# A change to a kernel

A Trainium2 kernel in raw Bass. Each change is traced through the code before it is run; then its result is given, and at the end why.

## The inputs

From the reference program:

~~~python
kernel_name = 'mk_cond_resid_d4_seqx_r4_0da226'
~~~

The reference program's inputs, by name, type and shape:

~~~text
x: float32 [2, 1024, 256]
cond_64: float32 [2, 64]
fside_16xSxS_0: float32 [16, 1024, 1024]
mask_BxS_bf1: bool [2, 1024]
mask_BxS_bk0: bool [2, 1024]
L0_cond_g_norm: float32 [256]
L0_cond_Wq: float32 [256, 1024]
L0_cond_Wkv: float32 [256, 128]
L0_cond_q_scale: float32 [64]
L0_cond_k_scale: float32 [64]
L0_cond_null_attn_bias: float32 [16]
L0_cond_w0: float32 [1, 256]
L0_cond_b0: float32 [256]
L0_cond_g0: float32 [256]
L0_cond_w1: float32 [256, 256]
L0_cond_b1: float32 [256]
L0_cond_g1: float32 [256]
L0_cond_w2: float32 [256, 16]
L0_cond_b2: float32 [16]
L0_cond_Wout: float32 [1024, 256]
L0_cond_g_out: float32 [256]
L1_cond_g_in: float32 [256]
L1_cond_null_attn_bias: float32 [16]
L1_cond_Wq: float32 [256, 1024]
L1_cond_Wkv: float32 [256, 128]
L1_cond_Wo: float32 [1024, 256]
L1_cond_g_out: float32 [256]
L2_cond_wt: float32 [8, 256]
L2_cond_wg: float32 [8, 64]
L2_cond_w_gate: float32 [8, 256, 128]
L2_cond_w_up: float32 [8, 256, 128]
L2_cond_w_down: float32 [8, 128, 256]
L2_cond_sw_gate: float32 [256, 256]
L2_cond_sw_up: float32 [256, 256]
L2_cond_sw_down: float32 [256, 256]
L3_cond_wt: float32 [8, 256]
L3_cond_wg: float32 [8, 64]
L3_cond_w_gate: float32 [8, 256, 128]
L3_cond_w_up: float32 [8, 256, 128]
L3_cond_w_down: float32 [8, 128, 256]
L3_cond_sw_gate: float32 [256, 256]
L3_cond_sw_up: float32 [256, 256]
L3_cond_sw_down: float32 [256, 256]
~~~

## The kernel

This version passes the check below. Parts that the changes do not touch are left out, as marked.

~~~python
import concourse.bass as bass
from concourse import mybir
from contextlib import ExitStack
F32 = mybir.dt.float32
F16 = mybir.dt.float16
I32 = mybir.dt.int32
U8 = mybir.dt.uint8
ALU = mybir.AluOpType
ACT = mybir.ActivationFunctionType
AX = mybir.AxisListType.X
P = 128
B, S, D = 2, 1024, 256
H, DH = 16, 64
INNER = H * DH
TILES = S // P
KC = D // P
HU = 4
HG = H // HU
UNITS = HG * B
STEPS = 2 * TILES
UW = HU * DH
E, M = 8, 128
SM = 256
G = 64
CHUNK = 4
CHUNKS = B * TILES // CHUNK
EB = E + SM // M
WS = 256.0
BIG = 60000.0
NEG = -1.0e30
EPS = 1e-5
TAB = S + P
class Plan:
    def __init__(self):
        self.steps = STEPS * UNITS * HU
        self.groups = []
        self.first_group = []
        for n in range(self.steps):
            self.first_group.append(len(self.groups))
            nk = self.tile(n) + 1
            for j in range(0, nk, 4):
                self.groups.append((n, j, min(4, nk - j)))
        self.first_group.append(len(self.groups))
    def tile(self, n):
        return (n // (UNITS * HU)) % TILES
    def layer(self, n):
        return n // (UNITS * HU * TILES)
    def unit(self, n):
        return n // HU
    def of(self, n):
        return range(self.first_group[n], self.first_group[n + 1])
    def at(self, n):
        return list(self.of(n)) if 0 <= n < self.steps else []
    def groups_done(self, n):
        return self.first_group[n + 1]
def model(nc, a, out):
    plan = Plan()
    N = plan.steps
    ctx = ExitStack()
    with ctx:
        def sb(name, shape, dt=F32):
            return ctx.enter_context(nc.sbuf_tensor(name, shape, dt))
        def pb(name, shape):
            return ctx.enter_context(nc.psum_tensor(name, shape, F32))
        def sem(name):
            return ctx.enter_context(nc.semaphore(name))
        table = nc.dram_tensor("rel_table", (H, P, TAB + P), F32).ap()
        x = sb("x", [P, B * TILES, D])
        bias = sb("bias", [P, 2, HU, S])
        moe_w = sb("moe_w", [P, 7680])
        wq = [sb(f"wq{i}", [P, 2, KC, INNER], F16) for i in range(2)]
        wkv = [sb(f"wkv{i}", [P, 2, KC, 2 * DH], F16) for i in range(2)]
        wo = [sb(f"wo{i}", [P, 2, INNER // P, D], F16) for i in range(2)]
        stage = sb("stage", [P, 2, 2048])
        k_a = [sb(f"k_a{i}", [P, B, S], F16) for i in range(2)]
        k_b = [sb(f"k_b{i}", [P, B, S], F16) for i in range(2)]
# ... lines 77 to 83 left out
        xt = sb("xt", [P, 2, 2, B, KC, P], F16)
        xn = sb("xn", [P, B, D])
# ... lines 86 to 106 left out
        ot_hi = sb("ot_hi", [P, UW], F16)
        ot_lo = sb("ot_lo", [P, UW], F16)
# ... lines 109 to 134 left out
        rel_f = sb("rel_f", [P, TILES])
        r_st = sb("r_st", [P, TILES, 6])
        r_mv = sb("r_mv", [P, TILES, 2])
        r_rs = sb("r_rs", [P, TILES])
        rh = moe_w[:, 0:2048].rearrange("p (k n) -> p k n", k=TILES)
        re = moe_w[:, 2048:4096].rearrange("p (k n) -> p k n", k=TILES)
        rht = moe_w[:, 4096:6144].rearrange("p (c k n) -> p c k n", c=KC, k=TILES)
        rvec = moe_w[:, 6144:7424].rearrange("p (v n) -> p v n", v=5)
        tab = moe_w[0:H, 0:TAB]
        wt_n = sb("wt_n", [E, 2, D])
        wg_n = sb("wg_n", [E, 2, G])
        cond_n = sb("cond_n", [B, G])
        wt_s = sb("wt_s", [P, 2, 2, KC, E], F16)
        wt_f = sb("wt_f", [P, 2, KC, E])
        wg_t = sb("wg_t", [G, 2, E])
        cond_t = sb("cond_t", [G, B])
        cond_b = p_lo[0:G, 0, :].bitcast(F32).rearrange("p (b n) -> p b n", b=B)
        lg_half = sb("lg_half", [P, 2, B, E])
        place = sb("place", [P, E])
# ... lines 154 to 163 left out
        def moe_view(layer, hl, off, n):
            base = 2 * off_base[off]
            size = off_size[off]
            return moe_h[layer][:, base + hl * size: base + hl * size + n]
# ... lines 168 to 175 left out
        aux = pb("aux", [P, 512])
        def heads(t, e):
            return t.rearrange("p (c e q) -> p e c q", e=2, q=P)[:, e]
        def free_banks(n):
            return 0 <= n < N - 4 and all(plan.tile(i) < TILES // 2 for i in range(n + 1, n + 4))
        def banks(n):
            if free_banks(n):
                return sc[1][:, 512:1024] if n % HU == 0 else aux, sc[n % 2][:, 512:1024]
            return aux, aux
        def sems(part, names):
            return {name: sem(part + "_" + name) for name in names.split()}
        setup = sems("setup", """mhalf ident rel kn0 place ones penalty big nss nrinv nkd nt nka nkb
                    mt cb lg lgh stats rstd z tanh h pt t mm tab""")
        s = sems("attn", """scores bias biased probs
                    pt p_hi p_lo pv
                    q_proj q_ss q_nd q_na q_t q_hi q_lo q_dup q_null null
                    x_st x_rs xn xt xt_hi xt_lo kv kv_act kv_r kv_d kv_v k_dup kt k_hi k_lo
                    d_null p_null denom r_den o_null o_raw o_n ot ot_hi ot_lo y y_s y_acc
                    y_st y_rs y_n x_new""")
        f = sems("moe", """xt xt_hi xt_lo logit shifted exp comb gu tenth leaky h h_hi h_lo down y out""")
        job_done = sem("job_done")
        dve_chain = sem("dve_chain")
        pool_chain = sem("pool_chain")
        table_in = [sem(f"table_in{i}") for i in range(HG)]
        table_rest = [sem(f"table_rest{i}") for i in range(HG)]
        s_bias = [sem(f"bias_in{i}") for i in range(2)]
        s_stage = [sem(f"stage_in{i}") for i in range(2)]
        s_in = {name: sem("in_" + name) for name in ("x", "rel", "w1", "w2", "head", "mask", "moe")}
        def bcast(ap, n):
            return bass.AP(ap.tensor, ap.offset, [[0, P], [1, n]])
        def flat(t):
            names_ = {3: "p a b -> p (a b)", 4: "p a b c -> p (a b c)"}
            return t.rearrange(names_[len(t.shape)]) if len(t.shape) > 2 else t
        jobs = []
        for i, pre in ((0, "L0_cond_"), (1, "L1_cond_")):
            w_o = a[pre + ("Wout" if i == 0 else "Wo")]
            jobs.append(([(a[pre + "Wkv"].rearrange("(k p) n -> p k n", p=P), 0, (KC, 2 * DH))],
                         [(flat(wkv[i][:, 0]), flat(wkv[i][:, 1]), 0, 256)], i, 2 * DH))
            jobs.append(([(a[pre + "Wq"].rearrange("(k p) n -> p k n", p=P), 0, (KC, INNER))],
                         [(flat(wq[i][:, 0]), flat(wq[i][:, 1]), 0, 2048)], i, INNER))
# ... lines 216 to 218 left out
            def ends(name):
                return moe_view(i, 0, name, sizes[name]), moe_view(i, 1, name, sizes[name])
# ... lines 221 to 231 left out
        PIECE = 256
        pieces = []
        job_end = []
# ... lines 235 to 247 left out
        def kv_acts(T):
            return 5 * min(T + 1, TILES) + 3 * max(0, T + 1 - TILES)
        def load_at(jn):
            return 4 * (jn - 3) + 1 + (TILES * HG // 2 if jn >= 6 else 0)
        def y_adds(u):
            T, at_ = divmod(u, UNITS)
            return T * (UNITS - B) + max(0, at_ - B + 1)
        def load_job(eng, jn):
            if jn >= 2:
                eng.wait_ge(job_done, job_end[jn - 2])
            for src, at_, (c, n_) in jobs[jn][0]:
                eng.dma_start(stage[:, jn % 2, at_:at_ + c * n_].rearrange("p (c n) -> p c n", c=c),
                              src).then_inc(s_stage[jn % 2], 16)
        def write_table(eng, hg, last):
            j0, j1 = (S - P, TAB) if last else (0, S - P)
            dst = bass.AP(table.tensor, hg * HU * P * (TAB + P) + j0,
                          [[P * (TAB + P), HU], [TAB + P + 1, P], [1, j1 - j0]])
            eng.dma_start(dst, tab[hg * HU:(hg + 1) * HU, j0:j1].unsqueeze(1).to_broadcast([HU, P, j1 - j0]))\
                .then_inc((table_in if last else table_rest)[hg], 16)
        def load_bias(eng, g):
            step, hg = g // HG, g % HG
            layer, t = step // TILES, step % TILES
            w = P * (t + 1)
            if g >= 2:
                eng.wait_ge(s["biased"], UNITS // HG * HU * (g - 1))
            if layer == 0:
                if step == 0:
                    eng.wait_ge(table_in[hg], 16)
                if step == 1:
                    eng.wait_ge(table_rest[hg], 16)
                src = table[hg * HU:(hg + 1) * HU, :, (TILES - 1 - t) * P + P - 1:TILES * P + P - 1]\
                    .rearrange("h p j -> p h j")
            else:
                src = a["fside_16xSxS_0"][hg * HU:(hg + 1) * HU, t * P:(t + 1) * P, 0:w]\
                    .rearrange("h p j -> p h j")
            eng.dma_start(bias[:, g % 2, :, 0:w], src).then_inc(s_bias[g % 2], 16)
        HEAD_LOADS = 13
        NU = N // HU
        U0 = NU // 2
        STEP_N = UNITS * HU
        FIRST, LAST = -20, N + 8
        TABLE_AT = {-17: 4, -15: 5, -14: 6, -10: 7, -8: 8}
        block = ctx.enter_context(nc.Block())
        @block.sync
        def _(sp):
            load_job(sp, 0)
            load_job(sp, 1)
            sp.dma_start(w1_sb[:, :, :], a["L0_cond_w1"].rearrange("(k p) n -> p k n", p=P)).then_inc(s_in["w1"], 16)
            sp.dma_start(w2_sb[:, :, :], a["L0_cond_w2"].rearrange("(k p) n -> p k n", p=P)).then_inc(s_in["w2"], 16)
            sp.dma_start(b2_sb[:, :], a["L0_cond_b2"].rearrange("(h a) -> h a", a=1)).then_inc(s_in["w2"], 16)
            load_job(sp, 2)
            sp.wait_ge(setup["tab"], 3)
            write_table(sp, 0, True)
            load_bias(sp, 0)
            for hg in range(1, HG):
                write_table(sp, hg, True)
            load_bias(sp, 1)
            write_table(sp, 0, False)
            n_jobs = 3
            for g in range(2, STEPS * HG):
                load_bias(sp, g)
                if g - 1 < HG:
                    write_table(sp, g - 1, False)
                if n_jobs < 10 and g == load_at(n_jobs) + 1:
                    load_job(sp, n_jobs)
                    n_jobs += 1
            for jn in range(n_jobs, len(jobs)):
                load_job(sp, jn)
            for ch in range(CHUNKS):
                sp.wait_ge(f["y"], CHUNK * EB * (CHUNKS + ch + 1))
                bt, t0 = divmod(ch * CHUNK, TILES)
                sp.dma_start(out[bt, t0 * P:(t0 + CHUNK) * P, :].rearrange("(t p) n -> p t n", p=P),
                             x[:, ch * CHUNK:(ch + 1) * CHUNK, :]).then_inc(f["out"], 16)
            sp.wait_ge(f["out"], 16 * CHUNKS)
        @block.gpsimd
        def _(pool):
            gp = nc.gpsimd
            chain = [0]
            def link(ins):
                chain[0] += 1
                ins.then_inc(pool_chain, 1)
                pool.wait_ge(pool_chain, chain[0])
# ... lines 330 to 339 left out
            def rel_rstd(r):
                pool.wait_ge(setup["stats"], r + 1)
                link(gp.tensor_scalar(r_rs[:, :], r_mv[:, :, 1], EPS, 0.0, ALU.add, ALU.add))
                gp.tensor_tensor(r_rs[:, :], r_rs[:, :], mhalf[:, 0:TILES], ALU.pow).then_inc(setup["rstd"], 1)
# ... lines 344 to 353 left out
            def piece(n):
                jn, hi, lo, at_, w, gain, gc = pieces[n]
                pool.wait_ge(s_stage[jn % 2], stage_value[jn])
                src = stage[:, jn % 2, at_:at_ + w]
                if gain is None:
                    link(gp.tensor_scalar(src, src, WS, 1.0, ALU.mult, ALU.mult))
                else:
                    link(gp.tensor_scalar(src, src, g_in[gain][:, gc:gc + 1], WS, ALU.mult, ALU.mult))
                link(gp.tensor_copy(hi, src))
                gp.tensor_tensor(lo, src, hi, ALU.subtract).then_inc(job_done, 1)
            split = [0]
            def split_to(n):
                while split[0] < n:
                    piece(split[0])
                    split[0] += 1
# ... lines 369 to 371 left out
            link(gp.tensor_tensor(null_r[:, :], null_r[:, :], mhalf[:, 0:1], ALU.pow))
            gp.tensor_scalar(null_r[:, :], null_r[:, :], 1e12, 1.0, ALU.min, ALU.mult).then_inc(setup["nrinv"], 1)
            for n in range(FIRST, LAST):
                m, k = divmod(n, HU)
# ... lines 376 to 418 left out
                for T in range(STEPS):
                    n0 = T * STEP_N
                    if n == n0 - 17:
                        pool.wait_ge(s["x_st"], T + 1)
                        link(gp.tensor_scalar(rstd[:, :], mv[:, :, 1], EPS, 0.0, ALU.add, ALU.add))
                        gp.tensor_tensor(rstd[:, :], rstd[:, :], mhalf[:, 0:B], ALU.pow).then_inc(s["x_rs"], 1)
                    if n == n0 - 11 and T < TILES:
                        pool.wait_ge(s["kv_act"], kv_acts(T))
                        link(gp.tensor_tensor(k_r[:, :], k_ss[:, :], mhalf[:, 0:B], ALU.pow))
                        gp.tensor_scalar(k_r[:, :], k_r[:, :], 1e12 / WS, 1.0, ALU.min, ALU.mult)\
                            .then_inc(s["kv_r"], 1)
                    if n == n0 - 9 and T < TILES:
                        pool.wait_ge(s["kv_d"], T + 1)
                        gp.tensor_copy(k_d[:, :, DH:2 * DH], k_d[:, :, 0:DH]).then_inc(s["k_dup"], 1)
                if k == 0 and 2 <= m <= NU + 1 and (m - 2) % UNITS >= B:
                    u = m - 2
# ... lines 435 to 447 left out
                        pool.wait_ge(s["y_n"], p_ + 1)
                        y_t = y_acc[:, bt, :]
                        link(gp.tensor_tensor(y_t, y_t, g_out[T // TILES][:, :], ALU.mult))
                        x_t = x[:, bt * TILES + T % TILES, :]
                        gp.tensor_tensor(x_t, x_t, y_t, ALU.add).then_inc(s["x_new"], 1)
                if n < 0 and split[0] < job_end[2]:
                    split_to(split[0] + 1)
                if k == 1 and job_end[2] <= split[0] < job_end[9] and n >= 2 * HU * load_at(pieces[split[0]][0]):
                    if split[0] == job_end[5]:
                        for hg in range(HG):
                            pool.wait_ge(table_rest[hg], 16)
                    split_to(split[0] + 1)
            split_to(job_end[9])
            pool.wait_ge(s["biased"], N)
            for en in range(2 * CHUNKS * EB):
                if split[0] < len(pieces):
                    split_to(split[0] + 1)
                pool.wait_ge(f["h_hi"], en + 1)
                gp.tensor_tensor(h_lo[:, en % 4, :], h_f[:, en % 2, :], h_hi[:, en % 4, :], ALU.subtract)\
                    .then_inc(f["h_lo"], 1)
        @block.scalar
        def _(act):
# ... lines 470 to 474 left out
            for i, pre in ((0, "L0_cond_"), (1, "L1_cond_")):
                act.dma_start(g_in[i][:, :], a[pre + ("g_norm" if i == 0 else "g_in")].rearrange("(k p) -> p k", p=P),
                              allow_slow_non_contiguous=True).then_inc(s_in["head"], 16)
                act.dma_start(g_out[i][:, :], bcast(a[pre + "g_out"], D)).then_inc(s_in["head"], 16)
                act.dma_start(null_b[i][:, :], bcast(a[pre + "null_attn_bias"], H)).then_inc(s_in["head"], 16)
# ... lines 480 to 490 left out
            def table_stage(p_):
                r, part = divmod(p_, 4)
                if part == 2:
                    act.wait_ge(setup["z"], r + 1)
                    ac.activation(re, rh, ACT.Tanh, scale=0.5).then_inc(setup["tanh"], 1)
                elif part == 3:
                    for kc in range(KC):
                        act.wait_ge(setup["pt"], KC * r + kc + 1)
                        ac.activation(rht[:, kc, :, :].rearrange("p k n -> p (k n)"), sc[kc][:, :], ACT.Copy)\
                            .then_inc(setup["t"], 1)
# ... lines 501 to 505 left out
            for n in range(FIRST, LAST):
# ... lines 507 to 511 left out
                if 0 <= i < N:
                    w = P * (plan.tile(i) + 1)
# ... lines 514 to 522 left out
                if k == 0 and 0 <= m - 2 < NU:
                    u = m - 2
                    act.wait_ge(s["y"], u + 1)
                    if u % UNITS < B:
                        if u >= UNITS:
                            act.wait_ge(s["x_new"], (u // UNITS - 1) * B + u % B + 1)
                        dst = y_acc[:, u % B, :]
                    else:
                        if y_adds(u) >= 2:
                            act.wait_ge(s["y_acc"], y_adds(u) - 1)
                        dst = y_s[:, :]
                    ac.activation(dst, first[:, 0:D], ACT.Copy, scale=1.0 / WS).then_inc(s["y_s"], 1)
                if k == 3 and 0 <= m + 2 < NU:
                    u = m + 2
# ... lines 537 to 543 left out
                    act.wait_ge(s["q_hi"], 2 * (u + 1))
                    ac.activation(q_a[0:DH, u % 2, :], q_b[0:DH, u % 2, :], ACT.Copy).then_inc(s["q_dup"], 1)
                if k == 1 and 0 <= m + 3 < NU:
                    u = m + 3
                    act.wait_ge(s["q_proj"], u + 1)
                    if u < U0:
                        if u >= 1:
# ... lines 551 to 556 left out
                def small():
                    for T in range(STEPS):
                        n0 = T * STEP_N
                        layer, t = divmod(T, TILES)
                        if n == n0 - 15:
                            act.wait_ge(s["xt"], T + 1)
                            if T >= 2:
                                act.wait_ge(s["q_proj"], UNITS * (T - 1))
                            ac.activation(xt[:, T % 2, 0, :, :, :].rearrange("p b c n -> p (b c n)"), second[:, :], ACT.Copy)\
                                .then_inc(s["xt_hi"], 1)
                        if n == n0 - 11:
                            act.wait_ge(s["kv"], T + 1)
                            if T >= 1:
                                act.wait_ge(s["kt"], T)
                            kv_ps = second[:, 0:B * 2 * DH].rearrange("p (b n) -> p b n", b=B)
                            if layer == 0:
                                for bt in range(B):
                                    ac.activation(k_sq[:, bt, :], kv_ps[:, bt, 0:DH], ACT.Square,
                                                  accum_out=k_ss[:, bt:bt + 1]).then_inc(s["kv_act"], 1)
                                    ac.activation(k_d[:, bt, 0:DH], kv_ps[:, bt, 0:DH], ACT.Copy).then_inc(s["kv_act"], 1)
                            else:
                                for i_ in range(2):
                                    ac.activation(k_d[:, :, i_ * DH:(i_ + 1) * DH], kv_ps[:, :, 0:DH], ACT.Copy,
                                                  scale=1.0 / WS).then_inc(s["kv_act"], 1)
                            ac.activation(v_s[layer][:, t::TILES, 0, :], kv_ps[:, :, DH:2 * DH], ACT.Copy, scale=1.0 / WS)\
                                .then_inc(s["kv_act"], 1)
                        if n == n0 - 7:
                            act.wait_ge(s["kt"], T + 1)
                            ac.activation(k_a[layer][:, :, t * P:(t + 1) * P],
                                          second[:, 0:B * P].rearrange("p (b n) -> p b n", b=B), ACT.Copy)\
                                .then_inc(s["k_hi"], 1)
                    if k == 2 and 0 <= m - 1 < NU:
                        u = m - 1
                        act.wait_ge(s["ot"], u + 1)
                        ac.activation(ot_hi[:, :], second[:, 0:UW], ACT.Copy).then_inc(s["ot_hi"], 1)
                now = plan.at(n)
                for j in range(max(1, len(now))):
                    if j < len(now):
                        gi = now[j]
                        nb = plan.groups[gi][2]
                        act.wait_ge(s["pt"], gi + 1)
                        if gi >= 4:
                            act.wait_ge(s["pv"], gi - 3)
                        ac.activation(p_hi[:, gi % 4, 0:nb * P], tp[gi % 2][:, 0:nb * P], ACT.Copy)\
# ... lines 601 to 603 left out
                if k == 3 and 0 <= m < NU:
                    u = m
                    act.wait_ge(s["d_null"], u + 1)
                    if u >= 1:
                        act.wait_ge(s["o_null"], u)
                    ac.activation(p_null[:, :], d_null[:, :], ACT.Exp).then_inc(s["p_null"], 1)
            def x_hi(cn):
                for kc, bank in enumerate((op, aux)):
                    act.wait_ge(f["xt"], KC * cn + kc + 1)
                    if cn >= 2 and kc == 0:
                        act.wait_ge(f["gu"], EB * (cn - 1))
                    ac.activation(mx_hi[:, cn % 2, kc, :], bank[:, :], ACT.Copy).then_inc(f["xt_hi"], 1)
            def gate_exp(cn):
                act.wait_ge(f["shifted"], cn + 1)
                ac.activation(gl[1][:, :, :], gl[0][:, :, :], ACT.Exp).then_inc(f["exp"], 1)
            x_hi(0)
            gate_exp(0)
            for en in range(2 * CHUNKS * EB):
                cn, e = divmod(en, EB)
                act.wait_ge(f["gu"], en + 1)
                if en >= 1:
                    act.wait_ge(f["leaky"], en)
                ac.activation(g_t, sc[en % 2][:, 0:512], ACT.Copy, scale=0.01 / WS).then_inc(f["tenth"], 1)
                act.wait_ge(f["h"], en + 1)
                if en >= 4:
                    act.wait_ge(f["down"], 2 * (en - 3))
                ac.activation(h_hi[:, en % 4, :], h_f[:, en % 2, :], ACT.Copy).then_inc(f["h_hi"], 1)
                if cn + 1 < 2 * CHUNKS and e == 4:
                    x_hi(cn + 1)
# ... lines 633 to 635 left out
        def _(dve):
            ve = nc.vector
            chain = [0]
            def link(ins):
                chain[0] += 1
                ins.then_inc(dve_chain, 1)
                dve.wait_ge(dve_chain, chain[0])
            def table_stage(p_):
                r, part = divmod(p_, 4)
                if r == 2:
                    for i in range(2):
                        dve.wait_ge(setup["mm"], 2 + i)
                        ve.tensor_scalar(tab[:, i * 512:(i + 1) * 512], tp[i][0:H, :], 0.5, b2_sb[:, 0:1],
                                         ALU.mult, ALU.add).then_inc(setup["tab"], 1)
                    ve.memset(tab[:, S:TAB], NEG).then_inc(setup["tab"], 1)
                elif part == 0:
                    if r == 0:
# ... lines 653 to 697 left out
            ve.tensor_tensor(kn_b[0:DH, :], aux[0:DH, 0:2 * P].rearrange("p (l n) -> p l n", l=2)[:, :, 0],
                             kn_a[0:DH, :], ALU.subtract).then_inc(setup["nkb"], 1)
            dve.wait_ge(setup["mt"], 1)
            link(ve.tensor_scalar(wt_f[:, :, :, :].rearrange("p l k e -> p (l k e)"), op[:, 0:32], WS, None, ALU.mult))
# ... lines 702 to 714 left out
            for n in range(FIRST, LAST):
# ... lines 716 to 728 left out
                if 0 <= i < N:
                    w = P * (plan.tile(i) + 1)
# ... lines 731 to 741 left out
                    else:
                        dve.wait_ge(s["bias"], g - TILES * HG + 1)
                    ve.tensor_tensor_reduce(out=biased[:, i % 2, 0:w], in0=sc[i % 2][:, 0:w],
                                            in1=bias[:, g % 2, i % HU, 0:w], scale=-1.0,
# ... lines 746 to 748 left out
                for T in range(STEPS):
# ... lines 750 to 752 left out
                    if n == n0 - 17:
# ... lines 754 to 758 left out
                        for bt in range(B):
                            last = ve.bn_aggr(mv[:, bt, :], st6[:, bt, :])
                        last.then_inc(s["x_st"], 1)
                    if n == n0 - 16:
                        dve.wait_ge(s["x_rs"], T + 1)
                        for bt in range(B):
                            last = ve.tensor_scalar(xn[:, bt, :], x[:, tiles[bt], :], mv[:, bt, 0:1],
                                                    rstd[:, bt:bt + 1], ALU.subtract, ALU.mult)
                        last.then_inc(s["xn"], 1)
                if k == 3 and 0 <= m + 2 < NU:
                    u = m + 2
                    dve.wait_ge(s["q_hi"], 2 * (u + 1))
                    for e in range(2):
                        ve.tensor_tensor(heads(q_a[DH:P, u % 2, :], e),
                                         first[e * DH:(e + 1) * DH, 0:UW].rearrange("p (c q) -> p c q", q=P),
                                         heads(q_b[0:DH, u % 2, :], e), ALU.subtract).then_inc(s["q_lo"], 1)
                def small():
                    for T in range(STEPS):
                        n0 = T * STEP_N
                        layer, t = divmod(T, TILES)
                        if n == n0 - 15:
                            dve.wait_ge(s["xt_hi"], T + 1)
                            ve.tensor_tensor(xt[:, T % 2, 1, :, :, :].rearrange("p b c n -> p (b c n)"), second[:, :],
                                             xt[:, T % 2, 0, :, :, :].rearrange("p b c n -> p (b c n)"), ALU.subtract)\
                                .then_inc(s["xt_lo"], 1)
                        if n == n0 - 11:
                            dve.wait_ge(s["kv_act"], kv_acts(T))
                            kv_ps = second[:, 0:B * 2 * DH].rearrange("p (b n) -> p b n", b=B)
                            ve.scalar_tensor_tensor(v_s[layer][:, t::TILES, 1, :], kv_ps[:, :, DH:2 * DH], 1.0 / WS,
                                                    v_s[layer][:, t::TILES, 0, :], ALU.mult, ALU.subtract)\
                                .then_inc(s["kv_v"], 1)
                        if n == n0 - 7:
                            dve.wait_ge(s["k_hi"], T + 1)
                            cols = slice(t * P, (t + 1) * P)
                            ve.tensor_tensor(k_b[layer][0:DH, :, cols],
                                             second[0:DH, 0:B * P].rearrange("p (b n) -> p b n", b=B),
                                             k_a[layer][0:DH, :, cols], ALU.subtract).then_inc(s["k_lo"], 1)
                    if k == 0 and 0 <= m + 1 < NU:
                        u = m + 1
                        hg = (u % UNITS) // B
                        dve.wait_ge(s["q_null"], u + 1)
                        if u >= 2:
                            dve.wait_ge(s["d_null"], u - 1)
                        ve.scalar_tensor_tensor(neg_null[:, u % 2, :], second[:, 0:HU], -1.0,
                                                null_b[u // U0][:, hg * HU:(hg + 1) * HU], ALU.mult, ALU.subtract)\
                            .then_inc(s["null"], 1)
                    if k == 2 and 0 <= m - 1 < NU:
                        u = m - 1
                        dve.wait_ge(s["ot_hi"], u + 1)
                        ve.tensor_tensor(ot_lo[:, :], second[:, 0:UW], ot_hi[:, :], ALU.subtract).then_inc(s["ot_lo"], 1)
                now = plan.at(n)
                for j in range(max(1, len(now))):
                    if j < len(now):
                        gi = now[j]
                        nb = plan.groups[gi][2]
                        dve.wait_ge(s["p_hi"], gi + 1)
                        ve.tensor_tensor(p_lo[:, gi % 4, 0:nb * P], tp[gi % 2][:, 0:nb * P],
                                         p_hi[:, gi % 4, 0:nb * P], ALU.subtract).then_inc(s["p_lo"], 1)
                    if j == 0:
                        small()
                for T in range(TILES):
                    if n == T * STEP_N - 10:
                        dve.wait_ge(s["kv_r"], T + 1)
                        for bt in range(B):
                            last = ve.scalar_tensor_tensor(k_d[:, bt, 0:DH], k_d[:, bt, 0:DH],
                                                           k_r[:, bt:bt + 1], k_scale[:, :], ALU.mult, ALU.mult)
                        last.then_inc(s["kv_d"], 1)
                for p_ in range(STEPS * B):
                    T, bt = divmod(p_, B)
# ... lines 828 to 832 left out
                    if n == HU * (mu + 2) + 2:
                        dve.wait_ge(s["y_rs"], p_ + 1)
                        ve.tensor_scalar(y_acc[:, bt, :], y_acc[:, bt, :], y_mv[:, 0:1], y_rs[:, 0:1],
                                         ALU.subtract, ALU.mult).then_inc(s["y_n"], 1)
            def x_lo(cn):
                for kc, bank in enumerate((op, aux)):
                    dve.wait_ge(f["xt_hi"], KC * cn + kc + 1)
                    ve.tensor_tensor(mx_lo[:, cn % 2, kc, :], bank[:, :], mx_hi[:, cn % 2, kc, :], ALU.subtract)\
                        .then_inc(f["xt_lo"], 1)
            def over_e(t_):
                return t_[:, :].unsqueeze(2).to_broadcast([P, CHUNK, E])
            def gate_shift(cn):
                layer, ch = divmod(cn, CHUNKS)
                bt = ch * CHUNK // TILES
                dve.wait_ge(f["logit"], cn + 1)
                link(ve.scalar_tensor_tensor(gl[2][:, :, :], aux[:, 0:CHUNK * E].rearrange("p (t e) -> p t e", t=CHUNK),
                                             0.5 / WS, lg_half[:, layer, bt, :].unsqueeze(1).to_broadcast([P, CHUNK, E]),
                                             ALU.mult, ALU.add))
                link(ve.reduce_max(gm[0][:, :], gl[2][:, :, :], AX))
                ve.tensor_tensor(gl[0][:, :, :], gl[2][:, :, :], over_e(gm[0]), ALU.subtract).then_inc(f["shifted"], 1)
            def gate_pick(cn):
                dve.wait_ge(f["exp"], cn + 1)
# ... lines 855 to 913 left out
        def _(pe):
            te = nc.tensor
            def three(out_, l_hi, l_lo, r_hi, r_lo, first, last):
                te.matmul(out_, l_hi, r_hi, start=first, stop=False)
                te.matmul(out_, l_hi, r_lo, start=False, stop=False)
                return te.matmul(out_, l_lo, r_hi, start=False, stop=last)
# ... lines 920 to 965 left out
            def release(b_):
                for sem_, value in free[b_]:
                    pe.wait_ge(sem_, value)
            def take(second_, *after):
                b_ = 2
                if free_banks(slot_n) and (second_ or slot_n % HU == 0):
                    b_ = slot_n % 2 if second_ else 1
                release(b_)
                free[b_] = after
            def pv(gi):
# ... lines 976 to 978 left out
                nk = plan.tile(n) + 1
# ... lines 980 to 982 left out
                if gi == plan.first_group[n] and plan.unit(n) % UNITS == 0 and h == 0:
                    pe.wait_ge(s["kv_v"], plan.unit(n) // UNITS + 1)
                pe.wait_ge(s["p_lo"], gi + 1)
                o_h = op[:, h * DH:(h + 1) * DH]
# ... lines 987 to 994 left out
            for n in range(FIRST, LAST):
# ... lines 996 to 1001 left out
                if 0 <= i < N:
                    layer, t, u = plan.layer(i), plan.tile(i), plan.unit(i)
# ... lines 1004 to 1007 left out
                    if h == 0:
                        pe.wait_ge(s["q_dup"], u + 1)
                        pe.wait_ge(s["q_lo"], 2 * (u + 1))
                        if u % UNITS == 0:
                            pe.wait_ge(s["k_lo"], u // UNITS + 1)
                    if i >= 2:
                        pe.wait_ge(s["biased"], i - 1)
# ... lines 1015 to 1026 left out
                if k == 0 and 0 <= m - 2 < NU:
                    u = m - 2
                    layer, hg = u // U0, (u % UNITS) // B
                    take(False, (s["y_s"], u + 1))
                    pe.wait_ge(s["ot_lo"], u + 1)
                    if u % U0 == 0:
                        pe.wait_ge(job_done, job_end[3 * layer + 2])
                    for cc in range(UW // P):
                        rows_ = hg * (UW // P) + cc
# ... lines 1036 to 1045 left out
                    for c in range(UW // P):
                        last = te.transpose(first[:, c * P:(c + 1) * P], q_n[:, u % 2, c * P:(c + 1) * P], ident[:, :])
                    last.then_inc(s["q_t"], 1)
                if k == 1 and 0 <= m + 3 < NU:
                    u = m + 3
                    layer = u // U0
                    T, hg, bt = u // UNITS, (u % UNITS) // B, u % B
                    take(False, (s["q_na"], u + 1), (s["q_ss"], HU * min(u + 1, U0)))
                    if hg == 0:
                        pe.wait_ge(s["xt_lo"], T + 1)
                        if T % TILES == 0:
                            pe.wait_ge(job_done, job_end[3 * layer + 1])
                    for kc in range(KC):
                        cols = slice(hg * UW, (hg + 1) * UW)
                        last = three(first[:, 0:UW], xt[:, T % 2, 0, bt, kc, :], xt[:, T % 2, 1, bt, kc, :],
                                     wq[layer][:, 0, kc, cols], wq[layer][:, 1, kc, cols],
                                     kc == 0, kc == KC - 1)
                    last.then_inc(s["q_proj"], 1)
                def small():
                    for T in range(STEPS):
                        n0 = T * STEP_N
                        layer, t = divmod(T, TILES)
                        if n == n0 - 15:
                            take(True, (s["xt_lo"], T + 1))
                            pe.wait_ge(s["xn"], T + 1)
                            for bt in range(B):
                                for kc in range(KC):
                                    at_ = (bt * KC + kc) * P
                                    last = te.transpose(second[:, at_:at_ + P], xn[:, bt, kc * P:(kc + 1) * P], ident[:, :])
                            last.then_inc(s["xt"], 1)
                        if n == n0 - 11:
                            take(True, (s["kv_v"], T + 1))
                            pe.wait_ge(s["xt_lo"], T + 1)
                            if t == 0:
                                pe.wait_ge(job_done, job_end[3 * layer])
                            for bt in range(B):
                                for kc in range(KC):
                                    last = three(second[:, bt * 2 * DH:(bt + 1) * 2 * DH],
                                                 xt[:, T % 2, 0, bt, kc, :], xt[:, T % 2, 1, bt, kc, :],
                                                 wkv[layer][:, 0, kc, :], wkv[layer][:, 1, kc, :],
                                                 kc == 0, kc == KC - 1)
                            last.then_inc(s["kv"], 1)
                        if n == n0 - 7:
                            take(True, (s["k_lo"], T + 1))
                            if layer == 0:
                                pe.wait_ge(s["k_dup"], T + 1)
                            for bt in range(B):
                                last = te.transpose(second[:, bt * P:(bt + 1) * P], k_d[:, bt, :], ident[:, :])
                            last.then_inc(s["kt"], 1)
                    if k == 0 and 0 <= m + 1 < NU:
                        u = m + 1
# ... lines 1097 to 1132 left out
            def x_t(cn):
                ch = cn % CHUNKS
                for kc, bank in enumerate((op, aux)):
# ... lines 1136 to 1138 left out
                    else:
                        pe.wait_ge(f["xt_lo"], KC * (cn - 1) + kc + 1)
                        if kc == 1:
                            pe.wait_ge(f["shifted"], cn)
                    if cn >= CHUNKS:
                        pe.wait_ge(f["y"], CHUNK * EB * (cn - CHUNKS + 1))
                    for i_ in range(CHUNK):
                        last = te.transpose(bank[:, i_ * P:(i_ + 1) * P], x[:, ch * CHUNK + i_, kc * P:(kc + 1) * P],
                                            ident[:, :])
                    last.then_inc(f["xt"], 1)
            def logits(cn):
                layer = cn // CHUNKS
                pe.wait_ge(f["xt_lo"], KC * (cn + 1))
                for i_ in range(CHUNK):
                    cols = slice(i_ * P, (i_ + 1) * P)
                    for kc in range(KC):
                        last = three(aux[:, i_ * E:(i_ + 1) * E], mx_hi[:, cn % 2, kc, cols], mx_lo[:, cn % 2, kc, cols],
                                     wt_s[:, layer, 0, kc, :], wt_s[:, layer, 1, kc, :], kc == 0, kc == KC - 1)
                last.then_inc(f["logit"], 1)
            def gate_up(en):
# ... lines 1159 to 1162 left out
                if cn % CHUNKS == 0:
                    pe.wait_ge(job_done, job_end[9 + 4 * layer] if e >= E else job_end[7 + 4 * layer])
                for name, at_ in (("gate", 0), ("up", 512)):
                    for kc in range(KC):
# ... lines 1167 to 1175 left out
            def down(en):
# ... lines 1177 to 1179 left out
                if cn % CHUNKS == 0:
                    pe.wait_ge(job_done, job_end[9 + 4 * layer] if e >= E else job_end[8 + 4 * layer])
                name, c0 = ("down", e * D) if e < E else ("sdown", (e - E) * D)
                size = 2048 if e < E else 512
# ... lines 1184 to 1205 left out
def kernel(**inputs):
# ... lines 1207 to 1211 left out
    for name, value in inputs.items():
# ... lines 1213 to 1216 left out
        aps[name] = nc.dram_tensor("in_" + name, v.shape, mybir.dt.from_np(v.dtype), kind="ExternalInput").ap()
    out = nc.dram_tensor("out", (B, S, D), F32, kind="ExternalOutput").ap()
# ... lines 1219 to 1221 left out
~~~

## The check

Each version is built for the chip and then run in the instruction-level simulator with its race detector on. The run must end, and the outputs must be finite and agree with the reference within bounds. A version can fail by a data race, a semaphore race, a deadlock, NaN or inf, wrong values, a read of memory that it has not written, or a refusal by the build. The simulator fills memory that was never written with NaN and refuses most reads of bytes that still belong to an earlier tile.

## Change 1, to the kernel above

~~~diff
--- before.py
+++ after.py
@@ -64,7 +64,7 @@
             return ctx.enter_context(nc.psum_tensor(name, shape, F32))
         def sem(name):
             return ctx.enter_context(nc.semaphore(name))
-        table = nc.dram_tensor("rel_table", (H, P, TAB + P), F32).ap()
+        table = nc.dram_tensor("rel_table", (H, TAB), F32).ap()
         x = sb("x", [P, B * TILES, D])
         bias = sb("bias", [P, 2, HU, S])
         moe_w = sb("moe_w", [P, 7680])
@@ -141,6 +141,7 @@
         rht = moe_w[:, 4096:6144].rearrange("p (c k n) -> p c k n", c=KC, k=TILES)
         rvec = moe_w[:, 6144:7424].rearrange("p (v n) -> p v n", v=5)
         tab = moe_w[0:H, 0:TAB]
+        xr = moe_w[:, 7168:7680].bitcast(F16).rearrange("p (a b c n) -> p a b c n", a=2, b=B, c=KC)
         wt_n = sb("wt_n", [E, 2, D])
         wg_n = sb("wg_n", [E, 2, G])
         cond_n = sb("cond_n", [B, G])
@@ -189,20 +190,24 @@
         s = sems("attn", """scores bias biased probs
                     pt p_hi p_lo pv
                     q_proj q_ss q_nd q_na q_t q_hi q_lo q_dup q_null null
-                    x_st x_rs xn xt xt_hi xt_lo kv kv_act kv_r kv_d kv_v k_dup kt k_hi k_lo
+                    x_st x_rs xn xt xt_hi xt_lo xr_hi xr_lo kv kv_act kv_r kv_d kv_v k_dup kt k_hi k_lo
                     d_null p_null denom r_den o_null o_raw o_n ot ot_hi ot_lo y y_s y_acc
                     y_st y_rs y_n x_new""")
         f = sems("moe", """xt xt_hi xt_lo logit shifted exp comb gu tenth leaky h h_hi h_lo down y out""")
         job_done = sem("job_done")
         dve_chain = sem("dve_chain")
         pool_chain = sem("pool_chain")
-        table_in = [sem(f"table_in{i}") for i in range(HG)]
-        table_rest = [sem(f"table_rest{i}") for i in range(HG)]
+        table_in = sem("table_in")
         s_bias = [sem(f"bias_in{i}") for i in range(2)]
         s_stage = [sem(f"stage_in{i}") for i in range(2)]
         s_in = {name: sem("in_" + name) for name in ("x", "rel", "w1", "w2", "head", "mask", "moe")}
         def bcast(ap, n):
             return bass.AP(ap.tensor, ap.offset, [[0, P], [1, n]])
+        def turned(t):
+            dims = [list(d) for d in t.ap]
+            step_, n_ = dims[-1]
+            dims[-1] = [-step_, n_]
+            return bass.AP(t.tensor, t.offset + (n_ - 1) * step_, dims)
         def flat(t):
             names_ = {3: "p a b -> p (a b)", 4: "p a b c -> p (a b c)"}
             return t.rearrange(names_[len(t.shape)]) if len(t.shape) > 2 else t
@@ -258,12 +263,9 @@
             for src, at_, (c, n_) in jobs[jn][0]:
                 eng.dma_start(stage[:, jn % 2, at_:at_ + c * n_].rearrange("p (c n) -> p c n", c=c),
                               src).then_inc(s_stage[jn % 2], 16)
-        def write_table(eng, hg, last):
-            j0, j1 = (S - P, TAB) if last else (0, S - P)
-            dst = bass.AP(table.tensor, hg * HU * P * (TAB + P) + j0,
-                          [[P * (TAB + P), HU], [TAB + P + 1, P], [1, j1 - j0]])
-            eng.dma_start(dst, tab[hg * HU:(hg + 1) * HU, j0:j1].unsqueeze(1).to_broadcast([HU, P, j1 - j0]))\
-                .then_inc((table_in if last else table_rest)[hg], 16)
+        def write_table(eng):
+            eng.wait_ge(setup["tab"], 3)
+            eng.dma_start(table[:, :], tab).then_inc(table_in, 16)
         def load_bias(eng, g):
             step, hg = g // HG, g % HG
             layer, t = step // TILES, step % TILES
@@ -271,12 +273,9 @@
             if g >= 2:
                 eng.wait_ge(s["biased"], UNITS // HG * HU * (g - 1))
             if layer == 0:
-                if step == 0:
-                    eng.wait_ge(table_in[hg], 16)
-                if step == 1:
-                    eng.wait_ge(table_rest[hg], 16)
-                src = table[hg * HU:(hg + 1) * HU, :, (TILES - 1 - t) * P + P - 1:TILES * P + P - 1]\
-                    .rearrange("h p j -> p h j")
+                if g == 0:
+                    eng.wait_ge(table_in, 16)
+                src = bass.AP(table.tensor, hg * HU * TAB + (TILES - 1 - t) * P, [[1, P], [TAB, HU], [1, w]])
             else:
                 src = a["fside_16xSxS_0"][hg * HU:(hg + 1) * HU, t * P:(t + 1) * P, 0:w]\
                     .rearrange("h p j -> p h j")
@@ -296,18 +295,12 @@
             sp.dma_start(w2_sb[:, :, :], a["L0_cond_w2"].rearrange("(k p) n -> p k n", p=P)).then_inc(s_in["w2"], 16)
             sp.dma_start(b2_sb[:, :], a["L0_cond_b2"].rearrange("(h a) -> h a", a=1)).then_inc(s_in["w2"], 16)
             load_job(sp, 2)
-            sp.wait_ge(setup["tab"], 3)
-            write_table(sp, 0, True)
+            write_table(sp)
             load_bias(sp, 0)
-            for hg in range(1, HG):
-                write_table(sp, hg, True)
             load_bias(sp, 1)
-            write_table(sp, 0, False)
             n_jobs = 3
             for g in range(2, STEPS * HG):
                 load_bias(sp, g)
-                if g - 1 < HG:
-                    write_table(sp, g - 1, False)
                 if n_jobs < 10 and g == load_at(n_jobs) + 1:
                     load_job(sp, n_jobs)
                     n_jobs += 1
@@ -454,8 +447,9 @@
                     split_to(split[0] + 1)
                 if k == 1 and job_end[2] <= split[0] < job_end[9] and n >= 2 * HU * load_at(pieces[split[0]][0]):
                     if split[0] == job_end[5]:
-                        for hg in range(HG):
-                            pool.wait_ge(table_rest[hg], 16)
+                        pool.wait_ge(table_in, 16)
+                    if split[0] == job_end[8]:
+                        pool.wait_ge(s["q_proj"], U0)
                     split_to(split[0] + 1)
             split_to(job_end[9])
             pool.wait_ge(s["biased"], N)
@@ -564,6 +558,14 @@
                                 act.wait_ge(s["q_proj"], UNITS * (T - 1))
                             ac.activation(xt[:, T % 2, 0, :, :, :].rearrange("p b c n -> p (b c n)"), second[:, :], ACT.Copy)\
                                 .then_inc(s["xt_hi"], 1)
+                            if layer == 0:
+                                if T >= 1:
+                                    act.wait_ge(s["q_proj"], UNITS * T)
+                                else:
+                                    act.wait_ge(setup["z"], 2)
+                                ac.activation(xr[:, 0, :, :, :].rearrange("p b c n -> p (b c) n"),
+                                              turned(second.rearrange("p (c n) -> p c n", n=P)), ACT.Copy)\
+                                    .then_inc(s["xr_hi"], 1)
                         if n == n0 - 11:
                             act.wait_ge(s["kv"], T + 1)
                             if T >= 1:
@@ -588,7 +590,9 @@
                     if k == 2 and 0 <= m - 1 < NU:
                         u = m - 1
                         act.wait_ge(s["ot"], u + 1)
-                        ac.activation(ot_hi[:, :], second[:, 0:UW], ACT.Copy).then_inc(s["ot_hi"], 1)
+                        o_t = second[:, 0:UW].rearrange("p (c q) -> p c q", q=P)
+                        ac.activation(ot_hi[:, :].rearrange("p (c q) -> p c q", q=P), turned(o_t) if u < U0 else o_t,
+                                      ACT.Copy).then_inc(s["ot_hi"], 1)
                 now = plan.at(n)
                 for j in range(max(1, len(now))):
                     if j < len(now):
@@ -778,9 +782,16 @@
                         layer, t = divmod(T, TILES)
                         if n == n0 - 15:
                             dve.wait_ge(s["xt_hi"], T + 1)
+                            if layer == 0:
+                                dve.wait_ge(s["xr_hi"], T + 1)
                             ve.tensor_tensor(xt[:, T % 2, 1, :, :, :].rearrange("p b c n -> p (b c n)"), second[:, :],
                                              xt[:, T % 2, 0, :, :, :].rearrange("p b c n -> p (b c n)"), ALU.subtract)\
                                 .then_inc(s["xt_lo"], 1)
+                            if layer == 0:
+                                ve.tensor_tensor(xr[:, 1, :, :, :].rearrange("p b c n -> p (b c) n"),
+                                                 turned(second.rearrange("p (c n) -> p c n", n=P)),
+                                                 xr[:, 0, :, :, :].rearrange("p b c n -> p (b c) n"), ALU.subtract)\
+                                    .then_inc(s["xr_lo"], 1)
                         if n == n0 - 11:
                             dve.wait_ge(s["kv_act"], kv_acts(T))
                             kv_ps = second[:, 0:B * 2 * DH].rearrange("p (b n) -> p b n", b=B)
@@ -805,7 +816,10 @@
                     if k == 2 and 0 <= m - 1 < NU:
                         u = m - 1
                         dve.wait_ge(s["ot_hi"], u + 1)
-                        ve.tensor_tensor(ot_lo[:, :], second[:, 0:UW], ot_hi[:, :], ALU.subtract).then_inc(s["ot_lo"], 1)
+                        o_t = second[:, 0:UW].rearrange("p (c q) -> p c q", q=P)
+                        ve.tensor_tensor(ot_lo[:, :].rearrange("p (c q) -> p c q", q=P), turned(o_t) if u < U0 else o_t,
+                                         ot_hi[:, :].rearrange("p (c q) -> p c q", q=P), ALU.subtract)\
+                            .then_inc(s["ot_lo"], 1)
                 now = plan.at(n)
                 for j in range(max(1, len(now))):
                     if j < len(now):
@@ -1052,12 +1066,15 @@
                     T, hg, bt = u // UNITS, (u % UNITS) // B, u % B
                     take(False, (s["q_na"], u + 1), (s["q_ss"], HU * min(u + 1, U0)))
                     if hg == 0:
+                        if layer == 0:
+                            pe.wait_ge(s["xr_lo"], T + 1)
                         pe.wait_ge(s["xt_lo"], T + 1)
                         if T % TILES == 0:
                             pe.wait_ge(job_done, job_end[3 * layer + 1])
                     for kc in range(KC):
                         cols = slice(hg * UW, (hg + 1) * UW)
-                        last = three(first[:, 0:UW], xt[:, T % 2, 0, bt, kc, :], xt[:, T % 2, 1, bt, kc, :],
+                        x_q = xr if layer == 0 else xt[:, T % 2]
+                        last = three(first[:, 0:UW], x_q[:, 0, bt, kc, :], x_q[:, 1, bt, kc, :],
                                      wq[layer][:, 0, kc, cols], wq[layer][:, 1, kc, cols],
                                      kc == 0, kc == KC - 1)
                     last.then_inc(s["q_proj"], 1)
@@ -1066,7 +1083,7 @@
                         n0 = T * STEP_N
                         layer, t = divmod(T, TILES)
                         if n == n0 - 15:
-                            take(True, (s["xt_lo"], T + 1))
+                            take(True, (s["xt_lo"], T + 1), (s["xr_lo"], min(T + 1, TILES)))
                             pe.wait_ge(s["xn"], T + 1)
                             for bt in range(B):
                                 for kc in range(KC):
~~~

### Trace

1. The diff, in order.
 - `table` shrinks from `(H, P, TAB + P)` to `(H, TAB)`.
 - New view `xr` over `moe_w[:, 7168:7680]` as F16.
 - New semaphores `xr_hi` and `xr_lo`; `table_in` becomes one semaphore and `table_rest` goes.
 - New helper `turned`, which reverses the last dim of an access pattern.
 - `write_table` becomes one plain DMA, and `load_bias` for layer 0 reads a pattern with partition step 1.
 - SP loses the seven further `write_table` calls.
 - Pool waits `table_in` at `job_end[5]` and `q_proj` at `job_end[8]`.
 - ACT and DVE write `xr` at `n0 - 15` and turn the `ot` copies for `u < U0`.
 - PE waits `xr_lo`, takes `xr` as the q operand in layer 0, and adds `xr_lo` to a bank's release list.

2. Bias indices. The old write put `tab[h, j]` at `table[h, p, p + j]`. The old load started at column `(7-t)*128 + 127`, so row p held `tab[h, (7-t)*128 + 127 - p + j]`. The new pattern `[[1, P], [TAB, HU], [1, w]]` gives row p `tab[h, (7-t)*128 + p + j]`. Row p now belongs to query 127 - p of the tile. The largest column is (7-t)*128 + 127 + 128(t+1) - 1 = 1150, below TAB = 1152. `NEG` starts at S = 1024: with query r = 127 - p the index reaches 1024 exactly when j > 128t + r, which is causal. The source overlaps itself, and the Trainium skill's DMA page lets a source repeat elements. Only a destination may not.

3. Does the query side turn to match? `xr` holds each 128-column block of x^T reversed, so column p of `xr` is query 127 - p. The q matmul takes `x_q = xr if layer == 0`, so q rows, their norms, `q_null`, scores, probabilities and `o_n` all run in reversed order. K and V come from `xt`, still natural. `ot` columns are reversed, and `turned(o_t) if u < U0` restores them in both `ot_hi` and `ot_lo`. U0 = 128 // 2 = 64 equals the layer boundary used by `layer = u // U0`. Layer 1 keeps the natural `fside` bias, `xt`, and an unturned `o_t`. The reversal is undone exactly once.

4. Shapes and legality. `xr` is 512 fp32 = 1024 fp16 = 2·2·2·128. `second` is 512 columns in order (bt, kc, n), and `"p b c n -> p (b c) n"` gives the same four blocks. `turned` yields dims [row, P], [128, 4], [-1, 128] starting at element 127, which stays inside each block. Partition dim 0 still steps one row. Each DVE op has one PSUM input and one SBUF input, all starting at partition 0. Is `second.rearrange` usable where `second` is the whole `aux` tensor? Elsewhere a slice comes first, but the language describes tensors with `rearrange`; no printed line refuses it. This stays a small open risk.

5. Table ordering. SP runs `eng.wait_ge(setup["tab"], 3)`, writes with `.then_inc(table_in, 16)`, and at g == 0 waits for 16. Later loads follow on SP, so they issue after that wait. Only one DMA increments `table_in`, so 16 means all landed. Pool waits for 16 at `split[0] == job_end[5]` before job 6, as it did for the old eight DMAs. The removed per-`hg` waits guarded writes that no longer exist.

6. `xr` reuse between tiles. It has one buffer, against two for `xt`. Tile T is written at n = 32T - 15. The last q projection of tile T-1 is u = 8T - 1, issued at n = 4(u-3) + 1 = 32T - 15, in the `k == 1` block ahead of the definition of `small()`. ACT waits `q_proj >= UNITS * T` = 8T, which counts u = 0..8T-1. T = 1 waits for 8 at n = 17, and T = 7 for 56 at n = 209. PE issues that projection before it needs anything from the new `xr`, so there is no cycle. Unit 8T comes at n = 32T - 11 and waits `xr_lo >= T + 1`; later units of the tile follow on PE. DVE writes `xr[:, 1]` after `xr_hi`, hence after the same projections.

7. PSUM bank. ACT reads `second` for `xt_hi` and then for `xr_hi`. Could DVE's `xt_lo` read collide with ACT's second read? DVE has `dve.wait_ge(s["xr_hi"], T + 1)` before it, so the reads are serial. The bank's next user waits for both `xt_lo` and `xr_lo`, with `min(T + 1, TILES)` capped at the 8 increments that exist. The `ot` copies keep the old `ot_hi` handshake.

8. `xr` against the setup data. `rvec` is 6144:7424 with five vectors of 256, so its last vector occupies 7168:7424, the bytes of `xr[:, 0]`. ACT at T = 0 waits `setup["z"] >= 2`, the second MLP round's z, after which ACT only takes a tanh of `rh` and copies `rht`. The producer of z is in the left-out part of `table_stage`.

9. Can that wait deadlock? ACT blocks at n = -15, and DVE at n = -15 blocks in `small()` on `xr_hi`. Round 1 runs part 0 at -17, part 1 at -15, and part 2 at -14. If DVE made z in part 2 at -14, the two would wait forever. ACT's part 2 begins by waiting for z, and z needs `rstd`, which follows `stats`. A z in part 1 fits that order, and DVE's left-out lines that could call `table_stage` before `small()` are at the loop's top. The printed lines show no z increment after `small()`, so no cycle is shown, but this is unseen.

10. `xr` against the MoE weights. The six layer-0 weights total 3·2048 + 3·512 = 7680 elements per half, and two fp16 halves fill `moe_w`. PE's waits make job 9 the shared-expert job (`job_end[9 + 4 * layer] if e >= E`). A 512-element weight in two halves takes 512 fp32 words, exactly 7168:7680 if it is last. The offsets are left out. Pool waits `q_proj >= U0` = 64 at the first piece of job 9, all layer-0 projections. `load_at(9)` = 24 + 1 + 16 = 41, so n >= 328, while unit 63 projects at n = 241; the wait cannot stall the pipeline. Jobs 7 and 8 start at n >= 264 and 296 without this wait, so only their offsets matter. Eight pieces per 2048-element job at one per four n finish in time, so the first piece of job 9 is met inside the loop, at n = 329.

11. `xt` in layer 0 is now read only by the kv matmuls. Tile T's kv is at n0 - 11, and ACT waits `kv >= T + 1` before overwriting that slot at T + 2. The semaphore count falls by five, and SBUF does not grow.

12. Weighing. The index algebra, the handshakes and the bank releases close. The riskiest access is the first `xr` write over `rvec` at n = -15, guarded by `act.wait_ge(setup["z"], 2)`; a late z would make it a deadlock, and the unseen offsets could make it a race. Neither is shown by the printed lines. The expected result is a pass.

Verdict before the run: it passes the check (chance of passing: 77 in 100).

### Result

The version passed the check. It also gave the right result on a Trainium2 chip.

## Why change 1 passed

A near version failed with a data race:

~~~text
PsumBankConflict: PSUM bank conflict (core 0): Activation READ(aux) and the earlier DVE READ(aux) both use PSUM bank 7, partitions 0-31, and nothing orders them: the earlier instruction is DVE instruction #86 and engine Activation is only synchronized with DVE instructions through #85.
Prior Instruction I-10895 : DVE TensorTensor wait:S[attn_xt_hi]>=1 out=[dt.float16@xt_set+512:[[2048, 128], [1, 512]]] in=[dt.float32@aux_set:[[512, 128], [1, 512]], dt.float16@xt_set:[[2048, 128], [1, 512]]] op=AluOpType.subtract  update:S[attn_xt_lo]++1
[cut]
~~~

From that version to this one:

~~~diff
--- before.py
+++ after.py
@@ -783,9 +783,10 @@
                         if n == n0 - 15:
                             dve.wait_ge(s["xt_hi"], T + 1)
+                            if layer == 0:
+                                dve.wait_ge(s["xr_hi"], T + 1)
                             ve.tensor_tensor(xt[:, T % 2, 1, :, :, :].rearrange("p b c n -> p (b c n)"), second[:, :],
                                              xt[:, T % 2, 0, :, :, :].rearrange("p b c n -> p (b c n)"), ALU.subtract)\
                                 .then_inc(s["xt_lo"], 1)
                             if layer == 0:
-                                dve.wait_ge(s["xr_hi"], T + 1)
                                 ve.tensor_tensor(xr[:, 1, :, :, :].rearrange("p b c n -> p (b c) n"),
                                                  turned(second.rearrange("p (c n) -> p c n", n=P)),
~~~

The place most easily broken is the bank of `second` at `n0 - 15` in layer 0, which is `aux` at T = 0. ACT now reads `second` twice, for `xt_hi` and then for `xr_hi`, and DVE reads it for `xt_lo` and `xr_lo`. In this version `dve.wait_ge(s["xr_hi"], T + 1)` stands before the first DVE read, so both ACT reads finish first.

In the near version that wait stood after the `xt_lo` subtract. DVE needed only `xt_hi`, which ACT raises after its first read. The message shows this at T = 0: the DVE instruction has `wait:S[attn_xt_hi]>=1`, reads `aux_set` and updates `attn_xt_lo`. It conflicts with an Activation `READ(aux)` on bank 7; moving only the `xr_hi` wait removes the conflict, so that read is the `xr_hi` copy.

The deciding rule is in the message and in the Trainium skill's PSUM page: two engines may not use one bank and quadrant at once, two reads included. That page measures ScalarE-read against VectorE-read as `PSUM_COLLISION`; no chip run of the near version is shown. Before the change ACT had no second read there, so `xt_hi` alone was enough.

PE's next use of the bank is held by `(s["xr_lo"], min(T + 1, TILES))`, and the reversed queries are undone by `turned(o_t) if u < U0`.

The trace in hindsight. Step 7 decided it: it asked whether DVE's `xt_lo` read could meet ACT's second read, and closed on the `xr_hi` wait standing before that read; the near version had the wait only after it.

Step 5 is false in "as it did for the old eight DMAs": Pool waited only on `table_rest`, four DMAs. Step 11 is false in "now read only by the kv matmuls": DVE's `xt_lo` subtract also reads the `xt` high half.

Step 9 rested on left-out `table_stage` lines and on a guess that z needs `rstd`. Step 10's weight layout rested on left-out offsets. The pass settles that `second.rearrange` builds, that z arrives without deadlock, and that no race on `moe_w` was found.

To carry over. When a change adds a second read of a PSUM bank on one engine, check that the other engine's accesses to that bank and quadrant are ordered with the new read, not only with the earlier one; two reads conflict too.
